# A change to a kernel

A Trainium2 kernel in raw Bass. Each change is traced through the code before it is run; then its result is given, and at the end why.

## The inputs

From the reference program:

~~~python
kernel_name = 'mk_metaformer_d1_conv_nchw2048_r4_ada68d'
_drawn_inputs = setup_inputs
def setup_inputs(seed: int=0):
    np.random.seed(seed)
    _w = jnp.asarray
    def _rec_inputs():
        import jax
        import jax.numpy as jnp
        _gk = jax.random.key(seed)
        x = -7.109e-05 + 0.9999 * jax.random.normal(jax.random.fold_in(_gk, 1), (8, 512, 16, 16), jnp.float32)
        return x
    x = _rec_inputs()
    def _L0_conv_setup():
        import jax, jax.numpy as jnp
        import numpy as np
        BN_EPS = 1e-05
        key = jax.random.key(seed)
        k1, k2 = jax.random.split(key)
        B, C, H, W = (8, 512, 16, 16)
        x = jax.random.normal(k1, (B, C, H, W), dtype=jnp.float32)
        cfc_w = jax.random.normal(k2, (C, 3), dtype=jnp.float32) * 0.1
        bn_w = jnp.ones((C,), dtype=jnp.float32)
        bn_b = jnp.zeros((C,), dtype=jnp.float32)
        return {'x': x, 'cfc_w': cfc_w, 'bn_w': bn_w, 'bn_b': bn_b}
    _L0_conv_all = _L0_conv_setup()
    _L0_conv_in = {k: v for k, v in _L0_conv_all.items() if k in ('cfc_w', 'bn_w', 'bn_b')}
    del _L0_conv_all
    def _L0_ffn_setup():
        import jax, jax.numpy as jnp
        import numpy as np
        def _glu(x, wg, wu, wd):
            return jax.nn.silu(x @ wg) * (x @ wu) @ wd
        key = jax.random.key(seed)
        ks = jax.random.split(key, 8)
        B, S, H, I, E = (4, 512, 512, 512, 8)
        s = 0.02
        return {'hidden_states': jax.random.normal(ks[0], (B, S, H), jnp.float32), 'router_w': jax.random.normal(ks[1], (E, H), jnp.float32) * s, 'w1': jax.random.normal(ks[2], (E, H, I), jnp.float32) * s, 'v1': jax.random.normal(ks[3], (E, H, I), jnp.float32) * s, 'w2': jax.random.normal(ks[4], (E, I, H), jnp.float32) * s, 'shared_gate': jax.random.normal(ks[5], (I, H), jnp.float32) * s, 'shared_up': jax.random.normal(ks[6], (I, H), jnp.float32) * s, 'shared_down': jax.random.normal(ks[7], (H, I), jnp.float32) * s}
    _L0_ffn_all = _L0_ffn_setup()
    _L0_ffn_in = {k: v for k, v in _L0_ffn_all.items() if k in ('router_w', 'w1', 'v1', 'w2', 'shared_gate', 'shared_up', 'shared_down')}
    del _L0_ffn_all
    return {'x': x, 'L0_conv_cfc_w': _L0_conv_in['cfc_w'], 'L0_conv_bn_w': _L0_conv_in['bn_w'], 'L0_conv_bn_b': _L0_conv_in['bn_b'], 'L0_ffn_router_w': _L0_ffn_in['router_w'], 'L0_ffn_w1': _L0_ffn_in['w1'], 'L0_ffn_v1': _L0_ffn_in['v1'], 'L0_ffn_w2': _L0_ffn_in['w2'], 'L0_ffn_shared_gate': _L0_ffn_in['shared_gate'], 'L0_ffn_shared_up': _L0_ffn_in['shared_up'], 'L0_ffn_shared_down': _L0_ffn_in['shared_down']}
def setup_inputs(seed=0):
    import zlib
    import numpy as np
    out = dict(_drawn_inputs(seed))
    spreads = {'L0_conv_bn_w': (1.0, 0.6), 'L0_conv_bn_b': (0.0, 0.522)}
    factors = {'L0_ffn_router_w': 2.829, 'L0_ffn_w1': 2.685}
    for name, (base, spread) in spreads.items():
        noise = np.random.default_rng([zlib.crc32(name.encode()), seed]).standard_normal(out[name].shape)
        drawn = base * np.exp(spread * noise) if base else spread * noise
        out[name] = jnp.asarray(drawn.astype(out[name].dtype))
    for name, factor in factors.items():
        out[name] = (out[name] * factor).astype(out[name].dtype)
    return out
~~~

## The kernel

This version passes the check below. Parts that the changes do not touch are left out, as marked.

~~~python
from contextlib import ExitStack
import concourse.bass as bass
from concourse import mybir
F32 = mybir.dt.float32
F32R = mybir.dt.float32r
BF16 = mybir.dt.bfloat16
I32 = mybir.dt.int32
U32 = mybir.dt.uint32
ALU = mybir.AluOpType
ACT = mybir.ActivationFunctionType
AX_X = mybir.AxisListType.X
ds = bass.ds
P = 128
LN_C_EPS = 1e-6
LN_T_EPS = 1e-5
BN_EPS = 1e-5
BIG = 2.0 ** 100
MEAN, STD, MAX = range(3)
GATE, UP, DOWN = range(3)
HI, LO = range(2)
RING = 4
SEARCH_FROM, SEARCH_TO = -24.0, 24.0
SEARCH_STEPS = 7
N_CONSTS = 12
FIELDS = 6
TPART = 16
BY_ACT = 768
BY_COPY = 8
EARLY_HI = 4
PREPARED_FIRST = 3
PREPARED = ((3,), (4,), (5,), (6, 7), (8,), (9,), (10, 11), (12,), (13,), (14,), (15,))
SPLIT_AFTER = (4, 5, 8)
GATES_AFTER = {6: 6, 8: 7}
STORED_GATES = range(2, 6)
SET_COL, SET2_COL, TOTAL_COL = range(3)
DUE_GU_COL, DUE_DOWN_COL, AT_COL, FIRST_COL, COLS = range(4, 9)
def program(nc, B, x_tok, conv_par, router, weights, xn_d, z_d, out):
    T, C = x_tok.shape
    TPB = T // B
    NT = T // P
    KC = C // P
    E = router.shape[1] // KC
    NSETS = weights.shape[0]
    NB = -(-(NT + E - 1) // RING) * RING
    NV = 3 * C
    SURE = (NT - 1) // RING * RING
    assert TPART * B == P and C == 512 and KC == 4 and TPB == 2 * P and NSETS == E + 1 and E == 8
    with ExitStack() as ctx:
        def sb(name, shape, dt=F32):
            return ctx.enter_context(nc.sbuf_tensor(name, shape, dt))
        def ps(name, shape, dt=F32):
            return ctx.enter_context(nc.psum_tensor(name, shape, dt))
        def sem(name):
            return ctx.enter_context(nc.semaphore(name))
        x_sb = sb("x_sb", [P, NT, C])
        w_parts = sb("w_parts", [P, 2, 3, 2, KC, C], F32R)
        w_raw = sb("w_raw", [P, 3, KC, C])
        xT = sb("xT", [P, RING, 2, KC, P], F32R)
        tiles = sb("tiles", [P, RING, C])
# ... lines 60 to 65 left out
        ident = sb("ident", [P, P])
# ... lines 67 to 78 left out
        eps = sb("eps", [P, 1])
        steps = sb("steps", [P, SEARCH_STEPS])
        logits_T = search_junk[0:2 * E, 0:2 * P].rearrange("p (a c) -> p a c", a=2)
        conv = sb("conv", [P, KC * 5])
# ... lines 83 to 101 left out
        warm = sb("warm", [P, 2])
# ... lines 103 to 109 left out
        GU = ps("GU", [P, 4, C])
        th = ps("th", [P, C])
        tx = ps("tx", [P, C])
        yb = ps("yb", [P, C])
        mb = ps("mb", [P, C])
        x_in = [sem(f"x_in{b}") for b in range(B)]
        conv_in = sem("conv_in")
        router_in = sem("router_in")
        w_in = [sem(f"w_in{k}") for k in range(3)]
        whi = sem("whi")
        wlo = sem("wlo")
        dve_own = sem("dve_own")
        pool_own = sem("pool_own")
# ... lines 123 to 148 left out
        gates_stored = sem("gates_stored")
# ... lines 150 to 152 left out
        warmed = sem("warmed")
        a_again = sem("a_again")
        x1_ready = sem("x1_ready")
        x1_measured = sem("x1_measured")
        x1_eps = sem("x1_eps")
        stats_b = sem("stats_b")
        rstd_b = sem("rstd_b")
        xn_ready = sem("xn_ready")
        xn_out = [sem(f"xn_out{u}") for u in range(RING)]
        tx_done = sem("tx_done")
        xhi = sem("xhi")
        xlo = sem("xlo")
        g_done = sem("g_done")
        u_done = sem("u_done")
        silu = sem("silu")
        hid_ready = sem("hid_ready")
# ... lines 169 to 189 left out
        RANKS, COUNTS = slice(0, NT * E), slice(NT * E, NT * E + E)
        SLOTS = slice(COUNTS.stop, COUNTS.stop + FIELDS * NB)
        block = ctx.enter_context(nc.Block(no_gpsimd_drain=True))
        def gate_rows(batch):
            return w_raw[:, DOWN, batch - STORED_GATES.start, :] if batch in STORED_GATES else mb[:, :]
        def routed_in(n):
            if n < 0:
                return (0, 1)
            held = PREPARED[n - 1][1:] if n else (2,)
            return held + PREPARED[n][:1]
        def tally(i):
            return (yb, mb)[i % 2][:, i:i + 1]
        def gu(parity, which):
            return GU[:, 2 * parity + which, :]
        def wset(q, k, part, kc):
            if isinstance(q, int):
                return w_parts[:, q, k, part, kc, :]
            return w_parts[:, ds(q, 1), k, part, kc, :].rearrange("p a c -> p (a c)")
        def stats_plane(s):
            return stats[:, :, :, s].rearrange("p b k -> p k b").unsqueeze(3).to_broadcast([P, KC, B, TPART])
        def spread_rows(of, to):
            return scratch[:, of * P:to * P].rearrange("p (s b r) -> p s b r", s=to - of, b=B)
        def tile_of(buf, t):
            if isinstance(t, int):
                return buf[:, t, :]
            return buf[:, ds(t, 1), :].rearrange("p a c -> p (a c)")
        def chosen_flat():
            at = 2 * NT * E + 2 * NT
            return rtmp[:, at:at + NT * E // 2].bitcast(BF16)
        def slot_matrices():
            inblk = scratch[:, 0:NT * P // 2].bitcast(BF16).rearrange("p (t s) -> p t s", s=P)
            sel = scratch[:, NT * P // 2:NT * (P + FIELDS * NB) // 2].bitcast(BF16).rearrange("p (t n) -> p t n", t=NT)
            return inblk, sel
        def table_entries(eng, c, cols):
            bounds = {SET_COL: (1, E), SET2_COL: (1, E), AT_COL: (1, E), TOTAL_COL: (NT, NB), FIRST_COL: (0, NB)}
            row = tab[0:1, c:c + 1, cols.start:cols.stop] if isinstance(c, int) else tab[0:1, ds(c, 1), cols.start:cols.stop]
            _, got = nc.values_load_multi_w_load_instructions(row.rearrange("p b c -> p (b c)"), engines=[eng.engine])
            return [nc.s_assert_within(v, *bounds[col]) if col in bounds else v for v, col in zip(got, cols)]
        def needed_blocks(eng):
            return table_entries(eng, 0, range(TOTAL_COL, TOTAL_COL + 1))[0]
        def groups(eng, step, last_two):
            needed = needed_blocks(eng)
            with eng.Fori(0, SURE // RING) as j:
                for u in range(RING):
                    step(j * RING + u, u, j, 0)
            with eng.Fori(0, (NB - SURE) // RING) as j:
                for u in range(RING):
                    b = j * RING + (SURE + u)
                    with eng.If(needed > b + 2):
                        step(b, u, j, SURE // RING)
                    with eng.If(needed == b + 2):
                        last_two(b, u, j, SURE // RING)
        @block.sync
        def _(sp):
            def load_w(q, k):
                src = weights[q, k] if isinstance(q, int) else weights[ds(q, 1), k, :, :].rearrange("a p n -> (a p) n")
                sp.dma_start(w_raw[:, k, :, :].rearrange("p k c -> p (k c)"), src).then_inc(w_in[k], 16)
            xv = x_tok.rearrange("(b t p) c -> b p t c", p=P, t=2)
            for b in range(B):
                sp.dma_start(x_sb[:, 2 * b:2 * b + 2, :], xv[b]).then_inc(x_in[b], 16)
            sp.dma_start(conv[:, :], conv_par).then_inc(conv_in, 16)
            sp.dma_start(router_w[:, :, :], router.rearrange("p (k e) -> p k e", k=KC)).then_inc(router_in, 16)
            for k in range(3):
                load_w(0, k)
            for k in (GATE, UP):
                sp.wait_ge(wlo, k + 1)
                load_w(1, k)
            def store_xn(t, u):
                sp.wait_ge(xn_ready, t + 1)
                sp.dma_start(xn_d[ds(t * P, P), :], tiles[:, u, :]).then_inc(xn_out[u], 16)
            def store_z(t):
                sp.wait_ge(y_used, t + 1)
                sp.dma_start(z_d[ds(t * P, P), :], tile_of(x_sb, t)).then_inc(z_out, 16)
            for t in range(PREPARED_FIRST):
                store_xn(t, t)
            for n in range(NT):
                for t in PREPARED[n] if n < len(PREPARED) else ():
                    store_xn(t, t % RING)
                if STORED_GATES.stop * 2 - 1 in (PREPARED[n] if n < len(PREPARED) else ()):
                    sp.wait_ge(wlo, 3)
                    sp.wait_ge(gate_used, STORED_GATES.stop * 2)
                    load_w(1, DOWN)
                store_z(n)
                if n - 1 in SPLIT_AFTER:
                    k = SPLIT_AFTER.index(n - 1)
                    sp.wait_ge(wlo, 3 + k + 1)
                    load_w(2, k)
            with sp.Fori(3, NSETS) as q:
                for k in range(3):
                    sp.wait_ge(wlo, q * 3 + (k - 2))
                    load_w(q, k)
        @block.gpsimd
        def _(pool):
            n_own = [0]
            def own(ins):
                n_own[0] += 1
                ins.then_inc(pool_own, 1)
                pool.wait_ge(pool_own, n_own[0])
# ... lines 288 to 306 left out
            def in_batch(compare, fill, base, step, tile):
                return pool.affine_select(out=tile[:, :, :], in_=tile[:, :, :], compare_op=compare, fill=fill, base=base,
                                          pattern=[[step, B], [0, TPART]], channel_multiplier=-1 if step > 0 else 1)
# ... lines 310 to 314 left out
            def token_rstd(b):
                pool.wait_ge(stats_a, b + 1)
                r, m = tok_rstd[:, 2 * b:2 * b + 2], tok_shift[:, 2 * b:2 * b + 2]
                pool.tensor_scalar(m, tok_mv[:, 2 * b:2 * b + 2, 0], -1.0, None, ALU.mult).then_inc(pool_own, 1)
                n_own[0] += 1
                own(pool.tensor_scalar(r, tok_mv[:, 2 * b:2 * b + 2, 1], LN_C_EPS, None, ALU.add))
                own(pool.tensor_tensor(r, r, powers[:, 0, 0:2], ALU.pow))
                pool.tensor_tensor(m, m, r, ALU.mult).then_inc(rstd_a, 1)
            def channel_std(b):
                pool.wait_ge(squares, 2 * (b + 1))
                own(pool.tensor_scalar(z[:, b, 2:4], z[:, b, 2:4], 1.0 / (TPB - 1), None, ALU.mult))
                pool.wait_ge(bank_measured, 2 * b + (1 if b < B - 1 else 0))
                own(pool.tensor_scalar(z[:, b, 0:2], stats[:, b, 0:2, STD], float(TPB) / (TPB - 1), None, ALU.mult))
                pool.tensor_tensor(stats[:, b, :, STD], z[:, b, :], powers[:, 1, 0:KC], ALU.pow).then_inc(std_done, 1)
# ... lines 329 to 340 left out
            def rstd_tile(t, u):
                pool.wait_ge(stats_b, t + 1)
                r = x1_rstd[:, u:u + 1]
                pool.tensor_tensor(r, x1_mv[:, u, 1:2], eps[:, 0:1], ALU.add).then_inc(x1_eps, 1)
                pool.wait_ge(x1_eps, t + 1)
                pool.tensor_tensor(r, r, powers[:, 0, 0:1], ALU.pow).then_inc(rstd_b, 1)
# ... lines 347 to 352 left out
            def rows(table, b):
                return bass.IndirectOffsetOnAxis(ap=table[:, b:b + 1], axis=0)
            def gather_x(b):
                pool.indirect_dma_start(xg[:, b % RING, :], None, xn_d[:, :], rows(tokidx, b)).then_inc(xg_in[b % RING], 16)
            def gather_z(b):
                pool.indirect_dma_start(zg[:, b % RING, :], None, z_d[:, :], rows(tokidx, b)).then_inc(zg_in[b % RING], 16)
            def scatter(b):
                pool.wait_ge(y_used, NT + b + 1)
                pool.indirect_dma_start(out[:, :], rows(scatidx, b), zg[:, b % RING, :], None,
                                        bounds_check=T - 1, oob_is_err=False).then_inc(o_out[b % RING], 16)
            def stored(b):
                pool.wait_ge(o_out[b % RING], 16 * (b // RING + 1))
# ... lines 365 to 374 left out
            def fetch_x(b):
                pool.wait_ge(tx_done, NT + b - RING + 1)
                gather_x(b)
# ... lines 378 to 400 left out
        def _(act):
            def split_hi(raw, hi):
                act.activation(hi, raw, ACT.Copy).then_inc(whi, 1)
            act.wait_ge(consts, N_CONSTS)
            act.activation(warm[:, 0:1], eps[:, 0:1], ACT.Sigmoid).then_inc(warmed, 1)
            def token_norm(b):
                act.wait_ge(rstd_a, b + 1)
                if b >= 2:
                    act.wait_ge(aT_ready, b - 1)
                for t in (2 * b, 2 * b + 1):
                    act.activation(tiles[:, t % RING, :], x_sb[:, t, :], ACT.Identity, bias=tok_shift[:, t:t + 1],
                                   scale=tok_rstd[:, t:t + 1]).then_inc(a_ready, 1)
# ... lines 413 to 431 left out
            def first_hi(c):
                k, kc = divmod(c, KC)
                if kc == 0:
                    act.wait_ge(w_in[k], 16)
                act.activation(w_parts[:, 0, k, HI, kc, :], w_raw[:, k, kc, :], ACT.Copy).then_inc(whi_first, 1)
            act.wait_ge(means_kept, 1)
            act.wait_ge(std_done, B)
            act.wait_ge(bank_measured, 2 * B)
            act.activation(spread_rows(BY_COPY, KC * 3), stats_plane(STD), ACT.Copy).then_inc(spread_act, 1)
            for c in range(EARLY_HI):
                first_hi(c)
# ... lines 443 to 452 left out
            def norm_a(t, u):
                if t >= RING:
                    act.wait_ge(xn_out[u], 16 * (t // RING))
                    act.wait_ge(tx_done, t - RING + 1)
                bias, scale = (v[:, t:t + 1] if isinstance(t, int) else v[:, ds(t, 1)] for v in (tok_shift, tok_rstd))
                act.activation(tiles[:, u, :], tile_of(x_sb, t), ACT.Identity, bias=bias, scale=scale).then_inc(a_again, 1)
            def x_hi(n, slot):
                act.wait_ge(tx_done, n + 1)
                act.activation(xT[:, slot, HI, :, :], tx[:, :].rearrange("p (k t) -> p k t", k=KC), ACT.Copy).then_inc(xhi, 1)
            def silu_gate(n, parity):
                act.wait_ge(g_done, n + 1)
                act.activation(hidden[:, parity, :], gu(parity, GATE), ACT.Silu).then_inc(silu, 1)
            def h_hi(n, parity):
                act.wait_ge(th_done, n + 1)
                act.activation(hT[:, parity, HI, :, :], th[:, :].rearrange("p (k t) -> p k t", k=KC), ACT.Copy).then_inc(hhi, 1)
            norm_a(0, 0)
            norm_a(1, 1)
            norm_a(2, 2)
            norm_a(3, 3)
            act.wait_ge(z_ready, 1)
            act.activation(gates[:, :, :], z[:, :, :], ACT.Sigmoid, scale=-1.0).then_inc(g_ready, 1)
            act.wait_ge(wlo, 3)
            for b in STORED_GATES:
                act.wait_ge(gates_spread, b)
                act.activation(gate_rows(b), th[:, :], ACT.Copy).then_inc(gates_stored, 1)
            act.activation(warm[:, 1:2], eps[:, 0:1], ACT.Silu).then_inc(warmed, 1)
            def keep_logits(t):
                act.wait_ge(logits, t + 1)
                act.activation(logits_T[:, t % 2, :], th[0:2 * E, 0:P], ACT.Copy).then_inc(logits_kept, 1)
            x_hi(0, 0)
            x_hi(1, 1)
            silu_gate(0, 0)
            keep_logits(0)
            x_hi(2, 2)
            keep_logits(1)
            for n in range(NT - 1):
# ... lines 489 to 518 left out
            def next_set(entries):
                due_gu, due_down, at, first = entries
                for ks, due in (((GATE, UP), due_gu), ((DOWN,), due_down)):
                    with act.If(due > 0):
                        act.wait_ge(y_done if ks == (DOWN,) else u_done, first + NT)
                        for k in ks:
                            act.wait_ge(w_in[k], at * 16 + 32)
                            split_hi(w_raw[:, k, :, :], w_parts[:, ds((at + 1) % 2, 1), k, HI, :, :].rearrange("p a k c -> p (a k) c"))
            def step(b, u, j, base):
                h_hi(b + NT, u % 2)
                x_hi(b + (NT + 2), u % 2)
                silu_gate(b + (NT + 1), 1 - u % 2)
                next_set(table_entries(act, b + 1, range(DUE_GU_COL, FIRST_COL + 1)))
            def last_two(b, u, j, base):
                h_hi(b + NT, u % 2)
                silu_gate(b + (NT + 1), 1 - u % 2)
                h_hi(b + (NT + 1), 1 - u % 2)
# ... lines 536 to 539 left out
        def _(dve):
            n_own = [0]
            def note(ins):
                n_own[0] += 1
                ins.then_inc(dve_own, 1)
            def settle():
                dve.wait_ge(dve_own, n_own[0])
            def own(ins):
                note(ins)
                settle()
            dve.wait_ge(iotas, 2)
            dve.tensor_scalar(pidx_i[:, 1:2], pidx_i[:, 1:2], TPART - 1, None, ALU.bitwise_and).then_inc(dve_own, 1)
            n_own[0] += 1
            own(dve.tensor_copy(iota_f[:, :], iota_i[:, :]))
            own(dve.tensor_copy(pidx[:, :], pidx_i[:, :]))
            dve.tensor_scalar(tile_start[:, :], iota_f[:, 0:NT], float(P), None, ALU.mult).then_inc(dve_own, 1)
            dve.tensor_scalar(rev8[:, :], iota_f[:, 0:E], -1.0, float(E), ALU.mult, ALU.add).then_inc(dve_own, 1)
            n_own[0] += 2
# ... lines 558 to 561 left out
            def banks(b):
                return GU[:, 2 * (b % 2):2 * (b % 2) + 2, :].rearrange("p a (h t) -> p a h t", t=TPB)
            def first_bank(b):
                dve.wait_ge(aT_ready, b + 1)
                for k in range(2):
                    note(dve.bn_stats(bn_parts[:, 2 + k, :], banks(b)[:, 0, k, :]))
                settle()
                for k in range(2):
                    note(dve.bn_aggr(stats[:, b, k, 0:2], bn_parts[:, 2 + k, :]))
                dve.tensor_reduce(stats[:, b, 0:2, MAX], banks(b)[:, 0, :, :], AX_X, ALU.max).then_inc(bank_measured, 1)
                settle()
            def second_bank(b):
                dve.wait_ge(squares, 2 * (b + 1))
                dve.tensor_reduce(stats[:, b, 2:4, MAX], banks(b)[:, 1, :, :], AX_X, ALU.max).then_inc(bank_measured, 1)
            def measure(tokens, channels):
                dve.wait_ge(x_in[tokens], 16)
                for h in range(2):
                    note(dve.bn_stats(bn_parts[:, h, :], x_sb[:, 2 * tokens + h, :]))
                if channels is not None:
                    dve.wait_ge(aT_ready, channels + 1)
                    for k in range(2):
                        note(dve.bn_stats(bn_parts[:, 2 + k, :], banks(channels)[:, 0, k, :]))
                settle()
                for h in range(2):
                    note(dve.bn_aggr(tok_mv[:, 2 * tokens + h, :], bn_parts[:, h, :]))
                dve.engine_nop().then_inc(stats_a, 1)
                if channels is not None:
                    for k in range(2):
                        note(dve.bn_aggr(stats[:, channels, k, 0:2], bn_parts[:, 2 + k, :]))
                    dve.tensor_reduce(stats[:, channels, 0:2, MAX], banks(channels)[:, 0, :, :], AX_X, ALU.max).then_inc(bank_measured, 1)
                    second_bank(channels)
                settle()
# ... lines 594 to 602 left out
            own(dve.tensor_copy(router_parts[:, :, HI, :], router_w[:, :, :]))
            dve.tensor_tensor(router_parts[:, :, LO, :], router_w[:, :, :], router_parts[:, :, HI, :].bitcast(F32), ALU.subtract).then_inc(router_ready, 1)
            dve.wait_ge(means, 2 * B)
            dve.tensor_scalar(stats[:, :, 2:4, MEAN], neg_mean[:, :, :], -1.0, None, ALU.mult).then_inc(means_kept, 1)
            dve.tensor_copy(spread_rows(0, KC), stats_plane(MAX)).then_inc(spread_ready, 1)
            dve.wait_ge(means_kept, 1)
            dve.tensor_copy(spread_rows(KC, 2 * KC), stats_plane(MEAN)).then_inc(spread_ready, 1)
            low, cnt, thr, v1, m2, cand, ahead = (search[:, i:i + 1] for i in (0, 1, 3, 4, 6, 7, 8))
            by_dve = NV - BY_ACT
            V = GU[:, :, :].rearrange("p a c -> p (a c)")
            V_dve, slices = V[:, 0:by_dve], V[:, by_dve:by_dve + P]
            junk = search_junk[:, 0:by_dve]
            dve.tensor_scalar(thr, low, steps[:, 0:1], None, ALU.add).then_inc(thr_ready, 1)
            dve.wait_ge(v_ready, 1)
            dve.wait_ge(thr_ready, 1)
            for i in range(SEARCH_STEPS):
                own(dve.tensor_scalar(junk, V_dve, thr, float((BY_ACT + 1 - NV) / 2), ALU.is_le, ALU.add, accum_out=cnt))
                dve.wait_ge(sign_summed, i + 1)
                dve.tensor_scalar(counts_bf[:, 0:1], cnt, -2.0, sign_sum[:, 0:1], ALU.mult, ALU.is_gt).then_inc(below, 1)
                if i:
# ... lines 623 to 634 left out
            def least_of_batch(n, least, mine):
                dve.tensor_tensor_reduce(folded, slices, pen, 1.0, 3e38, ALU.add, ALU.min, mine).then_inc(least_ready, 1)
                dve.wait_ge(least_spread, n)
                own(dve.tensor_tensor_reduce(folded, tx[:, (n - 1) * P:n * P], others_f, 1.0, 3e38, ALU.add, ALU.min, least))
# ... lines 639 to 648 left out
            dve.wait_ge(medians_ready, 1)
            cw = conv[:, 0:KC * 3].unsqueeze(1).to_broadcast([P, B, KC * 3])
            medians = tx[:, 2 * P:3 * P].rearrange("p (b r) -> p b r", b=B)[:, :, 0:1]
            own(dve.tensor_tensor(stats_tmp[:, :, :], stats_f, medians.to_broadcast([P, B, KC * 3]), ALU.subtract))
            own(dve.tensor_tensor(stats_f, stats_tmp[:, :, :], stats_tmp[:, :, :], ALU.mult))
            own(dve.tensor_tensor(stats_f, stats_f, stats_tmp[:, :, :], ALU.mult))
            dve.wait_ge(conv_in, 16)
            own(dve.tensor_tensor(stats_tmp[:, :, :], stats_f, cw, ALU.mult))
            own(dve.tensor_reduce(z[:, :, :], stats_tmp[:, :, :].rearrange("p b (k s) -> p b k s", s=3), AX_X, ALU.add))
            bnw = conv[:, 3 * KC:4 * KC].unsqueeze(1).to_broadcast([P, B, KC])
            bnb = conv[:, 4 * KC:5 * KC].unsqueeze(1).to_broadcast([P, B, KC])
            own(dve.scalar_tensor_tensor(out=z[:, :, :], in0=z[:, :, :], scalar=-1.0 / (1.0 + BN_EPS) ** 0.5, in1=bnw, op0=ALU.mult, op1=ALU.mult))
            dve.tensor_tensor(z[:, :, :], z[:, :, :], bnb, ALU.subtract).then_inc(z_ready, 1)
            def gate_tile(t, u, batch):
                buf, xt = tiles[:, u, :], tile_of(x_sb, t)
                dve.wait_ge(a_again, t + 1)
                if batch in STORED_GATES:
                    dve.wait_ge(gates_stored, batch - STORED_GATES.start + 1)
                else:
                    dve.wait_ge(gates_spread, batch + 1 if batch > 1 else 1 + batch * (len(STORED_GATES) + 1))
                dve.tensor_tensor(buf, buf, gate_rows(batch), ALU.mult).then_inc(gate_used, 1)
                dve.wait_ge(gate_used, t + 1)
                dve.tensor_tensor(xt, xt, buf, ALU.add).then_inc(x1_ready, 1)
                dve.wait_ge(z_ready, 1)
                dve.wait_ge(x1_ready, t + 1)
                dve.bn_stats(bn_parts[:, u, :], xt).then_inc(x1_measured, 1)
                dve.wait_ge(z_ready, 1)
                dve.wait_ge(x1_measured, t + 1)
                dve.bn_aggr(x1_mv[:, u, :], bn_parts[:, u, :]).then_inc(stats_b, 1)
            def norm_tile(t, u):
                dve.wait_ge(rstd_b, t + 1)
                dve.tensor_scalar(tiles[:, u, :], tile_of(x_sb, t), x1_mv[:, u, 0:1], x1_rstd[:, u:u + 1], ALU.subtract, ALU.mult).then_inc(xn_ready, 1)
            def x_lo(n, slot):
                dve.wait_ge(xhi, n + 1)
                dve.tensor_tensor(xT[:, slot, LO, :, :], tx[:, :].rearrange("p (k t) -> p k t", k=KC),
                                  xT[:, slot, HI, :, :].bitcast(F32), ALU.subtract).then_inc(xlo, 1)
            def take_logits(n, bank):
                tiles_in = routed_in(n - 1)
                first, many = tiles_in[0], len(tiles_in)
                dve.wait_ge(logits_turned, tiles_in[-1] + 1)
                dve.tensor_copy(logit_parts[:, first:first + many, :],
                                bank[:, 0:many * 2 * E].rearrange("p (t e) -> p t e", t=many)).then_inc(logits_used, 1)
            def h_lo(n, parity):
                dve.wait_ge(hhi, n + 1)
                dve.tensor_tensor(hT[:, parity, LO, :, :], th[:, :].rearrange("p (k t) -> p k t", k=KC),
                                  hT[:, parity, HI, :, :].bitcast(F32), ALU.subtract).then_inc(hlo, 1)
            def gated(n, parity):
                dve.wait_ge(silu, n + 1)
                dve.wait_ge(u_done, n + 1)
                dve.tensor_tensor(hidden[:, parity, :], hidden[:, parity, :], gu(parity, UP), ALU.mult).then_inc(hid_ready, 1)
            def add_shared(t):
                dve.wait_ge(y_done, t + 1)
                xt = tile_of(x_sb, t)
                dve.tensor_tensor(xt, xt, yb[:, :], ALU.add).then_inc(y_used, 1)
            def lo_of(k, at):
                dve.wait_ge(whi, at * 3 + (k + 1))
                dve.wait_ge(wlo, at * 3 + (k + 3))
                if isinstance(at, int):
                    lo, hi = (w_parts[:, (at + 1) % 2, k, part, :, :] for part in (LO, HI))
                else:
                    lo, hi = (w_parts[:, ds((at + 1) % 2, 1), k, part, :, :].rearrange("p a k c -> p (a k) c") for part in (LO, HI))
                dve.tensor_tensor(lo, w_raw[:, k, :, :], hi.bitcast(F32), ALU.subtract).then_inc(wlo, 1)
            gate_tile(0, 0, 0)
            gate_tile(1, 1, 0)
            norm_tile(0, 0)
            norm_tile(1, 1)
            x_lo(0, 0)
            gate_tile(2, 2, 1)
            x_lo(1, 1)
            norm_tile(2, 2)
            gated(0, 0)
            x_lo(2, 2)
            for n, prepared in enumerate(PREPARED):
# ... lines 722 to 738 left out
            def carve(space, at, *widths):
                cuts = [at + sum(widths[:i]) for i in range(len(widths) + 1)]
                return [space[:, i:j] for i, j in zip(cuts, cuts[1:])]
            def by_tile(v):
                return v.rearrange("p (t e) -> p t e", e=E)
            TE = NT * E
# ... lines 745 to 755 left out
            def choose():
                dve.wait_ge(logits_used, len(PREPARED) + 1)
                for u in range(RING):
                    dve.wait_ge(xn_out[u], 16 * (NT // RING))
                own(dve.tensor_tensor(L, logit_parts[:, :, 0:E], logit_parts[:, :, E:2 * E], ALU.add))
                own(dve.tensor_reduce(mx, L, AX_X, ALU.max))
                dve.tensor_scalar(route_w[:, :], mx, -1.0, None, ALU.mult).then_inc(w_ready, 1)
                own(dve.tensor_tensor(score, L, mx.unsqueeze(2).to_broadcast(inT), ALU.is_equal))
                rev = rev8[:, :].unsqueeze(1).to_broadcast(inT)
                own(dve.tensor_tensor(score, score, rev, ALU.mult))
                own(dve.tensor_reduce(best, score, AX_X, ALU.max))
                dve.tensor_tensor(chosen, best.unsqueeze(2).to_broadcast(inT), rev, ALU.is_equal).then_inc(chosen_ready, 1)
# ... lines 768 to 783 left out
            def place():
                dve.tensor_tensor(inblk, iota_f[:, :].unsqueeze(1).to_broadcast([P, NT, P]),
                                  slot_bj[:, 1, :].unsqueeze(2).to_broadcast([P, NT, P]), ALU.is_equal).then_inc(sel_ready, 1)
                own(dve.tensor_tensor(blk, iota_f[:, 0:NB].unsqueeze(1).to_broadcast([P, NT, NB]),
                                      slot_bj[:, 0, :].unsqueeze(2).to_broadcast([P, NT, NB]), ALU.is_equal))
# ... lines 789 to 801 left out
            def slot_tables():
                dve.wait_ge(slots_done, 1)
                S = mb[:, SLOTS].rearrange("p (f b) -> p f b", f=FIELDS)
# ... lines 805 to 820 left out
            def block_experts():
                own(dve.tensor_tensor(c3, end_e.unsqueeze(1).to_broadcast(be), bidx.unsqueeze(2).to_broadcast(be), ALU.is_le))
                own(dve.tensor_reduce(e_b, c3, AX_X, ALU.add))
                own(dve.tensor_scalar(e_b, e_b, float(E - 1), None, ALU.min))
                own(dve.tensor_tensor(oh, iota_f[0:1, 0:E].unsqueeze(1).to_broadcast(be), e_b.unsqueeze(2).to_broadcast(be), ALU.is_equal))
                own(dve.tensor_tensor(c3, oh, first_e.unsqueeze(1).to_broadcast(be), ALU.mult))
                own(dve.tensor_reduce(first_b, c3, AX_X, ALU.add))
                own(dve.tensor_tensor(c3, oh, n_e.unsqueeze(1).to_broadcast(be), ALU.mult))
                own(dve.tensor_reduce(nblk_b, c3, AX_X, ALU.add))
# ... lines 830 to 847 left out
            def add_routed(n, b, u, count, bank=yb):
                dve.wait_ge(y_done, n + 1)
                dve.wait_ge(zg_in[u], count)
                dve.scalar_tensor_tensor(out=zg[:, u, :], in0=bank[:, :], scalar=slotinfo[:, 2, ds(b, 1)], in1=zg[:, u, :],
                                         op0=ALU.mult, op1=ALU.add).then_inc(y_used, 1)
# ... lines 853 to 880 left out
            def step(b, u, j, base):
                h_lo(b + NT, u % 2)
                x_lo(b + (NT + 2), u % 2)
                gated(b + (NT + 1), 1 - u % 2)
                due_gu, due_down, at = table_entries(dve, b + 1, range(DUE_GU_COL, AT_COL + 1))
                with dve.If(due_gu > 0):
                    lo_of(GATE, at)
                add_routed(b + NT, b, u, j * 16 + 16 * (base + 1))
                with dve.If(due_gu > 0):
                    lo_of(UP, at)
                with dve.If(due_down > 0):
                    lo_of(DOWN, at)
            def last_two(b, u, j, base):
                h_lo(b + NT, u % 2)
                gated(b + (NT + 1), 1 - u % 2)
                h_lo(b + (NT + 1), 1 - u % 2)
                add_routed(b + NT, b, u, j * 16 + 16 * (base + 1))
                add_routed(b + (NT + 1), b + 1, (u + 1) % RING, j * 16 + 16 * (base + 1 + (u + 1) // RING), mb)
# ... lines 899 to 904 left out
        def _(pe):
            pe.wait_ge(consts, N_CONSTS)
            def keep_warm(n, bank=th):
                for _ in range(n):
                    pe.matmul(bank[:, :], ones_bf[:, :], ones_bf[:, 0:1].to_broadcast([P, C]), start=True, stop=True)
            for b in range(B):
# ... lines 911 to 914 left out
                for h in range(2):
                    t = 2 * b + h
                    pe.wait_ge(a_ready, t + 1)
                    for k in range(KC):
                        last = pe.transpose(aT[:, k, h * P:(h + 1) * P], tiles[:, t % RING, k * P:(k + 1) * P], ident[:, :])
                last.then_inc(aT_ready, 1)
            keep_warm(9)
            pe.wait_ge(squares, 2 * B)
            pe.wait_ge(bank_measured, 2 * B)
            V = GU[:, :, :].rearrange("p a c -> p (a c)")
# ... lines 925 to 931 left out
            pe.wait_ge(std_done, B)
            pe.transpose(V[:, NV - BY_ACT:NV - BY_ACT + P], stats_rows[:, :, :].rearrange("p b r -> p (b r)"), ident[:, :]).then_inc(v_ready, 1)
            mates = same_batch[:, :, :].rearrange("p b r -> p (b r)")
            for i in range(SEARCH_STEPS):
                pe.wait_ge(below, i + 1)
                pe.matmul(tally(i), mates, counts_bf[:, 0:1], start=True, stop=True).then_inc(n_below, 1)
                keep_warm(4)
            def to_all(to, column):
                return pe.transpose(tx[:, to * P:(to + 1) * P], search[:, column:column + 1].to_broadcast([P, P]), ident[:, :])
# ... lines 941 to 943 left out
            pe.wait_ge(v1_counted, 1)
            pe.matmul(tally(SEARCH_STEPS), mates, counts_bf[:, 1:2], start=True, stop=True).then_inc(n_upto_v1, 1)
            pe.wait_ge(least_ready, 2)
            to_all(1, 10).then_inc(least_spread, 1)
            pe.wait_ge(median_ready, 1)
            to_all(2, 7).then_inc(medians_ready, 1)
            keep_warm(9)
            def spread_gate(b):
                if b == 0:
                    pe.wait_ge(g_ready, 1)
                elif b in STORED_GATES:
                    pe.wait_ge(gates_stored, b - STORED_GATES.start)
                elif b == STORED_GATES.stop:
                    pe.wait_ge(gate_used, 4)
                else:
                    pe.wait_ge(gate_used, 2 * b)
                bank = th if b in STORED_GATES else mb
                for k in range(KC):
                    last = pe.transpose(bank[:, k * P:(k + 1) * P], gates[:, b, k:k + 1].to_broadcast([P, P]), ident[:, :])
                last.then_inc(gates_spread, 1)
            def transpose_x(n, src):
                if not (isinstance(n, int) and n == 0):
                    pe.wait_ge(xlo, n)
                for k in range(KC):
                    last = pe.transpose(tx[:, k * P:(k + 1) * P], src[:, k * P:(k + 1) * P], ident[:, :])
                last.then_inc(tx_done, 1)
            def transpose_h(n, parity):
                pe.wait_ge(hid_ready, n + 1)
                for k in range(KC):
                    last = pe.transpose(th[:, k * P:(k + 1) * P], hidden[:, parity, k * P:(k + 1) * P], ident[:, :])
                last.then_inc(th_done, 1)
            def product(dst, left, q, k, amid=None):
                i = 0
                for kc in range(KC):
                    for lp, wp in ((HI, HI), (HI, LO), (LO, HI)):
                        last = pe.matmul(dst, left[:, lp, kc, :], wset(q, k, wp, kc), start=(i == 0), stop=(i == 3 * KC - 1))
                        i += 1
                    if kc == 1 and amid:
                        amid()
                return last
            def gate_product(n, slot, parity, q, before, amid=None):
                pe.wait_ge(wlo, before + 1)
                pe.wait_ge(xlo, n + 1)
                product(gu(parity, GATE), xT[:, slot], q, GATE, amid).then_inc(g_done, 1)
            def up_product(n, slot, parity, q, before):
                pe.wait_ge(wlo, before + 2)
                product(gu(parity, UP), xT[:, slot], q, UP).then_inc(u_done, 1)
            def down_product(n, parity, q, before, amid=None):
                pe.wait_ge(wlo, before + 3)
                pe.wait_ge(hlo, n + 1)
                product(yb[:, :], hT[:, parity], q, DOWN, amid).then_inc(y_done, 1)
            def route(t, slot):
                pe.wait_ge(xlo, t + 1)
                if t == 0:
                    pe.wait_ge(gates_stored, len(STORED_GATES))
                else:
                    pe.wait_ge(logits_kept, t)
                for kc in range(KC):
                    for lp in (HI, LO):
                        last = pe.matmul(th[0:2 * E, 0:P], router_parts[:, kc, :, :].rearrange("p h e -> p (h e)"), xT[:, slot, lp, kc, :],
                                         start=(kc == 0 and lp == HI), stop=(kc == KC - 1 and lp == LO))
                last.then_inc(logits, 1)
            def turn_logits(n, bank):
                for i, t in enumerate(routed_in(n - 1)):
                    pe.wait_ge(logits_kept, t + 1)
                    pe.transpose(bank[:, i * 2 * E:(i + 1) * 2 * E], logits_T[:, t % 2, :], ident[0:2 * E, 0:2 * E]).then_inc(logits_turned, 1)
            def prepare(t):
                pe.wait_ge(xn_ready, t + 1)
                transpose_x(t, tiles[:, t % RING, :])
            pe.wait_ge(router_ready, 1)
            spread_gate(0)
            for b in STORED_GATES:
                spread_gate(b)
                keep_warm(1, yb)
            spread_gate(1)
            keep_warm(2, yb)
            prepare(0)
            prepare(1)
            gate_product(0, 0, 0, 0, 0)
            route(0, 0)
            up_product(0, 0, 0, 0, 0)
            prepare(2)
            route(1, 1)
            for n, prepared in enumerate(PREPARED):
                first, second = prepared[0], prepared[1:]
# ... lines 1029 to 1047 left out
            def rank():
                pe.wait_ge(chosen_ready, 1)
                oh = chosen_flat()
                pe.matmul(mb[:, RANKS], upper[:, :], oh, start=True, stop=False)
                pe.matmul(mb[:, COUNTS], ones_bf[:, :], oh[:, 0:E], start=False, stop=False)
                for i in range(NT):
                    after = NT - (i == 0) - i
                    last = pe.matmul(mb[:, (i + 1) * E:(i + 1 + after) * E].rearrange("p (t e) -> p t e", e=E), ones_bf[:, :],
                                     oh[:, i * E:(i + 1) * E].unsqueeze(1).to_broadcast([P, after, E]),
                                     start=False, stop=(i == NT - 1))
                last.then_inc(rank_done, 1)
            def fill_slots():
                inblk, sel = slot_matrices()
                pe.wait_ge(sel_ready, 1 + FIELDS)
                for i in range(NT):
                    last = pe.matmul(mb[:, SLOTS], inblk[:, i, :], sel[:, i, :], start=(i == 0), stop=(i == NT - 1))
                last.then_inc(slots_done, 1)
            n = len(PREPARED)
            gate_product(n + 1, 0, 0, 0, 0, lambda: turn_logits(n, tx))
# ... lines 1067 to 1091 left out
            def step(b, u, j, base):
                n = b + NT
                ahead = (u + 2) % RING
                at, after = table_entries(pe, b, range(SET_COL, SET2_COL + 1))
                gate_product(n + 1, 1 - u % 2, 1 - u % 2, after % 2, after * 3)
                transpose_h(n, u % 2)
                pe.wait_ge(xg_in[ahead], j * 16 + 16 * (base + 1 + (u + 2) // RING))
                transpose_x(n + 2, xg[:, ahead, :])
                up_product(n + 1, 1 - u % 2, 1 - u % 2, after % 2, after * 3)
                down_product(n, u % 2, at % 2, at * 3)
            def last_two(b, u, j, base):
                n = b + NT
                at, after = table_entries(pe, b, range(SET_COL, SET2_COL + 1))
                gate_product(n + 1, 1 - u % 2, 1 - u % 2, after % 2, after * 3)
                transpose_h(n, u % 2)
                up_product(n + 1, 1 - u % 2, 1 - u % 2, after % 2, after * 3)
                down_product(n, u % 2, at % 2, at * 3, lambda: transpose_h(n + 1, 1 - u % 2))
                pe.wait_ge(wlo, after * 3 + 3)
                pe.wait_ge(hlo, n + 2)
                product(mb[:, :], hT[:, 1 - u % 2], after % 2, DOWN).then_inc(y_done, 1)
            pe.wait_ge(tables, 1)
            groups(pe, step, last_two)
def kernel(x, L0_conv_cfc_w, L0_conv_bn_w, L0_conv_bn_b, L0_ffn_router_w, L0_ffn_w1, L0_ffn_v1, L0_ffn_w2,
# ... lines 1115 to 1119 left out
    batch, chans, height, width = x.shape
    kc = chans // P
    def chunks(a):
        a = np.asarray(a).reshape(kc, P, -1)
        return np.ascontiguousarray(a.transpose(1, 0, 2)).reshape(P, -1)
# ... lines 1125 to 1133 left out
    ins = [nc.dram_tensor(n, a.shape, F32, kind="ExternalInput").ap() for n, a in arrays.items()]
    xn_d = nc.dram_tensor("xn_d", x_tok.shape, F32).ap()
    z_d = nc.dram_tensor("z_d", x_tok.shape, F32).ap()
    out = nc.dram_tensor("out", x_tok.shape, F32, kind="ExternalOutput").ap()
# ... lines 1138 to 1142 left out
~~~

## The check

Each version is built for the chip and then run in the instruction-level simulator with its race detector on. The run must end, and the outputs must be finite and agree with the reference within bounds. A version can fail by a data race, a semaphore race, a deadlock, NaN or inf, wrong values, a read of memory that it has not written, or a refusal by the build. The simulator fills memory that was never written with NaN and refuses most reads of bytes that still belong to an earlier tile.

## Change 1, to the kernel above

~~~diff
--- before.py
+++ after.py
@@ -113,6 +113,7 @@
         yb = ps("yb", [P, C])
         mb = ps("mb", [P, C])
         x_in = [sem(f"x_in{b}") for b in range(B)]
+        x_first = sem("x_first")
         conv_in = sem("conv_in")
         router_in = sem("router_in")
         w_in = [sem(f"w_in{k}") for k in range(3)]
@@ -159,6 +160,9 @@
         rstd_b = sem("rstd_b")
         xn_ready = sem("xn_ready")
         xn_out = [sem(f"xn_out{u}") for u in range(RING)]
+        tx_half = sem("tx_half")
+        xhi_half = sem("xhi_half")
+        xlo_half = sem("xlo_half")
         tx_done = sem("tx_done")
         xhi = sem("xhi")
         xlo = sem("xlo")
@@ -245,7 +249,9 @@
                 src = weights[q, k] if isinstance(q, int) else weights[ds(q, 1), k, :, :].rearrange("a p n -> (a p) n")
                 sp.dma_start(w_raw[:, k, :, :].rearrange("p k c -> p (k c)"), src).then_inc(w_in[k], 16)
             xv = x_tok.rearrange("(b t p) c -> b p t c", p=P, t=2)
-            for b in range(B):
+            sp.dma_start(x_sb[:, 0, :], xv[0][:, 0, :]).then_inc(x_first, 16)
+            sp.dma_start(x_sb[:, 1, :], xv[0][:, 1, :]).then_inc(x_in[0], 16)
+            for b in range(1, B):
                 sp.dma_start(x_sb[:, 2 * b:2 * b + 2, :], xv[b]).then_inc(x_in[b], 16)
             sp.dma_start(conv[:, :], conv_par).then_inc(conv_in, 16)
             sp.dma_start(router_w[:, :, :], router.rearrange("p (k e) -> p k e", k=KC)).then_inc(router_in, 16)
@@ -471,15 +477,19 @@
             norm_a(3, 3)
             act.wait_ge(z_ready, 1)
             act.activation(gates[:, :, :], z[:, :, :], ACT.Sigmoid, scale=-1.0).then_inc(g_ready, 1)
+            act.activation(warm[:, 1:2], eps[:, 0:1], ACT.Silu).then_inc(warmed, 1)
             act.wait_ge(wlo, 3)
             for b in STORED_GATES:
                 act.wait_ge(gates_spread, b)
-                act.activation(gate_rows(b), th[:, :], ACT.Copy).then_inc(gates_stored, 1)
-            act.activation(warm[:, 1:2], eps[:, 0:1], ACT.Silu).then_inc(warmed, 1)
+                act.activation(gate_rows(b), (th, tx)[b % 2][:, :], ACT.Copy).then_inc(gates_stored, 1)
             def keep_logits(t):
                 act.wait_ge(logits, t + 1)
                 act.activation(logits_T[:, t % 2, :], th[0:2 * E, 0:P], ACT.Copy).then_inc(logits_kept, 1)
-            x_hi(0, 0)
+            for half in range(2):
+                act.wait_ge(tx_half if half == 0 else tx_done, 1)
+                ks = slice(2 * half, 2 * half + 2)
+                act.activation(xT[:, 0, HI, ks, :], (th, tx)[half][:, :].rearrange("p (k t) -> p k t", k=KC)[:, ks, :],
+                               ACT.Copy).then_inc(xhi_half if half == 0 else xhi, 1)
             x_hi(1, 1)
             silu_gate(0, 0)
             keep_logits(0)
@@ -574,8 +584,8 @@
                 dve.wait_ge(squares, 2 * (b + 1))
                 dve.tensor_reduce(stats[:, b, 2:4, MAX], banks(b)[:, 1, :, :], AX_X, ALU.max).then_inc(bank_measured, 1)
             def measure(tokens, channels):
-                dve.wait_ge(x_in[tokens], 16)
                 for h in range(2):
+                    dve.wait_ge(x_first if tokens == 0 and h == 0 else x_in[tokens], 16)
                     note(dve.bn_stats(bn_parts[:, h, :], x_sb[:, 2 * tokens + h, :]))
                 if channels is not None:
                     dve.wait_ge(aT_ready, channels + 1)
@@ -613,6 +623,10 @@
             V_dve, slices = V[:, 0:by_dve], V[:, by_dve:by_dve + P]
             junk = search_junk[:, 0:by_dve]
             dve.tensor_scalar(thr, low, steps[:, 0:1], None, ALU.add).then_inc(thr_ready, 1)
+            dve.wait_ge(conv_in, 16)
+            cw_ks = conv[:, 0:KC * 3].rearrange("p (k s) -> p k s", s=3)
+            own(dve.tensor_tensor(cw_ks, cw_ks, conv[:, 3 * KC:4 * KC].unsqueeze(2).to_broadcast([P, KC, 3]), ALU.mult))
+            own(dve.tensor_scalar(cw_ks, cw_ks, -1.0 / (1.0 + BN_EPS) ** 0.5, None, ALU.mult))
             dve.wait_ge(v_ready, 1)
             dve.wait_ge(thr_ready, 1)
             for i in range(SEARCH_STEPS):
@@ -652,14 +666,11 @@
             own(dve.tensor_tensor(stats_tmp[:, :, :], stats_f, medians.to_broadcast([P, B, KC * 3]), ALU.subtract))
             own(dve.tensor_tensor(stats_f, stats_tmp[:, :, :], stats_tmp[:, :, :], ALU.mult))
             own(dve.tensor_tensor(stats_f, stats_f, stats_tmp[:, :, :], ALU.mult))
-            dve.wait_ge(conv_in, 16)
             own(dve.tensor_tensor(stats_tmp[:, :, :], stats_f, cw, ALU.mult))
             own(dve.tensor_reduce(z[:, :, :], stats_tmp[:, :, :].rearrange("p b (k s) -> p b k s", s=3), AX_X, ALU.add))
-            bnw = conv[:, 3 * KC:4 * KC].unsqueeze(1).to_broadcast([P, B, KC])
             bnb = conv[:, 4 * KC:5 * KC].unsqueeze(1).to_broadcast([P, B, KC])
-            own(dve.scalar_tensor_tensor(out=z[:, :, :], in0=z[:, :, :], scalar=-1.0 / (1.0 + BN_EPS) ** 0.5, in1=bnw, op0=ALU.mult, op1=ALU.mult))
             dve.tensor_tensor(z[:, :, :], z[:, :, :], bnb, ALU.subtract).then_inc(z_ready, 1)
-            def gate_tile(t, u, batch):
+            def mix_tile(t, u, batch):
                 buf, xt = tiles[:, u, :], tile_of(x_sb, t)
                 dve.wait_ge(a_again, t + 1)
                 if batch in STORED_GATES:
@@ -669,12 +680,17 @@
                 dve.tensor_tensor(buf, buf, gate_rows(batch), ALU.mult).then_inc(gate_used, 1)
                 dve.wait_ge(gate_used, t + 1)
                 dve.tensor_tensor(xt, xt, buf, ALU.add).then_inc(x1_ready, 1)
+            def measure_tile(t, u):
+                xt = tile_of(x_sb, t)
                 dve.wait_ge(z_ready, 1)
                 dve.wait_ge(x1_ready, t + 1)
                 dve.bn_stats(bn_parts[:, u, :], xt).then_inc(x1_measured, 1)
                 dve.wait_ge(z_ready, 1)
                 dve.wait_ge(x1_measured, t + 1)
                 dve.bn_aggr(x1_mv[:, u, :], bn_parts[:, u, :]).then_inc(stats_b, 1)
+            def gate_tile(t, u, batch):
+                mix_tile(t, u, batch)
+                measure_tile(t, u)
             def norm_tile(t, u):
                 dve.wait_ge(rstd_b, t + 1)
                 dve.tensor_scalar(tiles[:, u, :], tile_of(x_sb, t), x1_mv[:, u, 0:1], x1_rstd[:, u:u + 1], ALU.subtract, ALU.mult).then_inc(xn_ready, 1)
@@ -709,10 +725,15 @@
                     lo, hi = (w_parts[:, ds((at + 1) % 2, 1), k, part, :, :].rearrange("p a k c -> p (a k) c") for part in (LO, HI))
                 dve.tensor_tensor(lo, w_raw[:, k, :, :], hi.bitcast(F32), ALU.subtract).then_inc(wlo, 1)
             gate_tile(0, 0, 0)
-            gate_tile(1, 1, 0)
+            mix_tile(1, 1, 0)
             norm_tile(0, 0)
+            measure_tile(1, 1)
+            for half in range(2):
+                dve.wait_ge(xhi_half if half == 0 else xhi, 1)
+                ks = slice(2 * half, 2 * half + 2)
+                dve.tensor_tensor(xT[:, 0, LO, ks, :], (th, tx)[half][:, :].rearrange("p (k t) -> p k t", k=KC)[:, ks, :],
+                                  xT[:, 0, HI, ks, :].bitcast(F32), ALU.subtract).then_inc(xlo_half if half == 0 else xlo, 1)
             norm_tile(1, 1)
-            x_lo(0, 0)
             gate_tile(2, 2, 1)
             x_lo(1, 1)
             norm_tile(2, 2)
@@ -947,17 +968,18 @@
             to_all(1, 10).then_inc(least_spread, 1)
             pe.wait_ge(median_ready, 1)
             to_all(2, 7).then_inc(medians_ready, 1)
-            keep_warm(9)
+            keep_warm(5)
             def spread_gate(b):
                 if b == 0:
                     pe.wait_ge(g_ready, 1)
                 elif b in STORED_GATES:
-                    pe.wait_ge(gates_stored, b - STORED_GATES.start)
+                    if b >= STORED_GATES.start + 2:
+                        pe.wait_ge(gates_stored, b - STORED_GATES.start - 1)
                 elif b == STORED_GATES.stop:
                     pe.wait_ge(gate_used, 4)
                 else:
                     pe.wait_ge(gate_used, 2 * b)
-                bank = th if b in STORED_GATES else mb
+                bank = (th, tx)[b % 2] if b in STORED_GATES else mb
                 for k in range(KC):
                     last = pe.transpose(bank[:, k * P:(k + 1) * P], gates[:, b, k:k + 1].to_broadcast([P, P]), ident[:, :])
                 last.then_inc(gates_spread, 1)
@@ -994,9 +1016,7 @@
                 product(yb[:, :], hT[:, parity], q, DOWN, amid).then_inc(y_done, 1)
             def route(t, slot):
                 pe.wait_ge(xlo, t + 1)
-                if t == 0:
-                    pe.wait_ge(gates_stored, len(STORED_GATES))
-                else:
+                if t:
                     pe.wait_ge(logits_kept, t)
                 for kc in range(KC):
                     for lp in (HI, LO):
@@ -1014,12 +1034,21 @@
             spread_gate(0)
             for b in STORED_GATES:
                 spread_gate(b)
-                keep_warm(1, yb)
+                keep_warm(1 + (b == STORED_GATES.start), yb)
+            keep_warm(5, yb)
             spread_gate(1)
             keep_warm(2, yb)
-            prepare(0)
-            prepare(1)
-            gate_product(0, 0, 0, 0, 0)
+            pe.wait_ge(gates_stored, len(STORED_GATES))
+            pe.wait_ge(xn_ready, 1)
+            for half in range(2):
+                for k in (2 * half, 2 * half + 1):
+                    last = pe.transpose((th, tx)[half][:, k * P:(k + 1) * P], tiles[:, 0, k * P:(k + 1) * P], ident[:, :])
+                last.then_inc(tx_half if half == 0 else tx_done, 1)
+            pe.wait_ge(wlo, 2)
+            for i in range(8):
+                pe.matmul(yb[:, 0:2 * P], wset(0, GATE, HI, i % KC)[:, 0:P], wset(0, UP, HI, i % KC)[:, 0:2 * P], start=True, stop=True)
+            pe.wait_ge(xlo_half, 1)
+            product(gu(0, GATE), xT[:, 0], 0, GATE, lambda: prepare(1)).then_inc(g_done, 1)
             route(0, 0)
             up_product(0, 0, 0, 0, 0)
             prepare(2)
~~~

### Trace

1. Hunks in order.
 - Four new semaphores: `x_first`, `tx_half`, `xhi_half`, `xlo_half`.
 - SP: batch 0's load becomes two DMAs into `x_sb[:, 0]` and `x_sb[:, 1]`.
 - ACT: the Silu warm-up moves before `wait_ge(wlo, 3)`; stored-gate copies read `(th, tx)[b % 2]`; `x_hi(0, 0)` becomes two halves, `th` columns 0:256 and `tx` columns 256:512.
 - DVE `measure`: a wait per tile.
 - DVE: `conv[:, 0:12]` is scaled in place by the BN weight and constant; the later scaling of `z` goes.
 - DVE: `gate_tile` splits into `mix_tile` and `measure_tile`; the first calls are reordered and `x_lo(0, 0)` becomes two halves.
 - PE: `keep_warm(9)` becomes 5; `spread_gate` alternates `th`/`tx` with new waits; `route(0)` loses its `gates_stored` wait; the first transpose and gate product are inlined, with `prepare(1)` amid and eight warm matmuls into `yb`.

2. Input load. `x_sb[:, 0, :]` and `xv[0][:, 0, :]` are both [128, 512]. Does anything read tile 0 after only `x_in[0]`? `measure` waits `x_first` for tokens 0, h 0, and `x_in[0]` for h 1, each to 16 with its own semaphore. The Trainium skill's DMA page says only the full 16 means landed; one semaphore per DMA satisfies that. ACT's `token_norm(0)` waits `rstd_a`, which Pool raises after `stats_a`, which DVE raises after both waits. Both tiles are covered.

3. Convolution weights. `conv_in` reaches 16 before the first in-place operation, and each is under `own`, so it completes before the next. `cw_ks` is [128, 4, 3] as (k s); the reduction later uses `"p b (k s) -> p b k s", s=3`, the same layout. The broadcast is `conv[:, 12:16]` indexed by k. The old result was sum(stats·cw)·bnw·c − bnb; the new is sum(stats·(cw·bnw·c)) − bnb: equal up to rounding. The sign −1 remains in c and `ACT.Sigmoid, scale=-1.0` is unchanged. `z` is reduced under `own`, then read by the subtraction. Both operands are SBUF; the values agree. The conv DMA waits on nothing, so the earlier wait cannot stall.

4. Stored gates, PE and ACT. PE order is b = 0, 2, 3, 4, 5, 1, so `gates_spread` goes 1 (b=0, `mb`), 2 (b=2, `th`), 3 (b=3, `tx`), 4 (b=4, `th`), 5 (b=5, `tx`), 6 (b=1, `mb`).
 - ACT waits `gates_spread` ≥ b: 2, 3, 4, 5, matching the bank read each time.
 - b=4 waits `gates_stored` ≥ 4−2−1 = 1: the `th` copy of b=2 is done. b=5 waits ≥ 2: the `tx` copy of b=3 is done.
 - b=2 and b=3 have no such wait. What was last read in `tx`? The medians, `tx[:, 2P:3P]`, by a DVE operation under `own`, before `z_ready`; ACT waits `z_ready` before `g_ready`; PE waits `g_ready` in `spread_gate(0)`. `th` was last written by PE's own `keep_warm`. While ACT reads one bank PE writes the other or `yb`, so no PSUM bank conflict follows (the PSUM page makes same bank and quadrant the condition).

5. `spread_gate(1)` waits `gate_used` ≥ 2. Is that reachable? DVE runs `gate_tile(0)` (gates_spread ≥ 1, raised first) then `mix_tile(1)`, both reading `mb`, before anything needing the later PE work. It is met, and `mb` is overwritten after both reads. DVE's batch 1 wait is `1 + 1*5` = 6, which b=1 raises.

6. First transpose. PE waits `gates_stored` ≥ 4, so both banks' copies have finished, then `xn_ready` ≥ 1. Half 0: k 0, 1 into `th`, `tx_half` = 1. Half 1: k 2, 3 into `tx`, `tx_done` = 1. ACT waits `tx_half`, writes HI chunks 0:2, raises `xhi_half`; waits `tx_done` ≥ 1, writes chunks 2:4, `xhi` = 1. DVE waits `xhi_half`, reads `th` and HI, raises `xlo_half`; then `xhi` ≥ 1, `xlo` = 1. Slices of `th`, `tx` and `xT` agree at [128, 2, 128]. ACT may read `tx` while DVE reads `th`: different banks. The totals of `tx_done`, `xhi`, `xlo` are one each, as for the former tile 0, so later counts hold.

7. Reuse of these banks. `route(0, 0)` writes `th[0:16, 0:128]` with no `gates_stored` wait: PE already waited for 4, and `xlo` ≥ 1 puts it after both half reads, since DVE's `th` read came before in the `xlo_half` wait as well. `transpose_x(1)` writes all of `tx` after `wait_ge(xlo, 1)`: DVE has read `tx`, and ACT's read preceded `xhi`. Closed.

8. The split gate product. PE waits `wlo` ≥ 2 and `xlo_half` ≥ 1. `product` does kc 0, 1 from chunks 0:2, calls `amid` after kc 1, and only then reads chunks 2, 3. Does anything order those? `prepare(1)` contains `wait_ge(xlo, 1)`, which follows DVE's second half. So kc 2, 3 are written. The interposed transposes target `tx`, not GU bank 0, so the accumulation bits there survive. GU bank 0's earlier readers (such as the search on DVE) come before the DVE steps behind `xlo_half`.

9. Deadlock inside `amid`. It needs `xn_ready` ≥ 2, from DVE `norm_tile(1, 1)`, now after the half x_lo's. Those need ACT's halves, which need only `tx_half` and `tx_done` = 1, both raised before the product. `norm_tile(1)` needs `rstd_b` 2, from `stats_b` 2, from `measure_tile(1, 1)`, issued earlier. No cycle. Next, ACT `x_hi(1, 1)` waits `tx_done` 2 from `amid`; `silu_gate(0)` waits `g_done` 1; `keep_logits(0)` waits `route(0)`; then `x_hi(2)` needs `prepare(2)`, which needs `xn_ready` 3 and `xlo` 2. DVE supplies these by `gate_tile(2)`, `x_lo(1)` and `norm_tile(2)`, none waiting on `silu`. Closed.

10. `mix_tile`/`measure_tile`. `measure_tile(0)` precedes `mix_tile(1)`; x1_ready counts 1 then 2, x1_measured 1 then 2. `norm_tile(0)` overwrites `tiles[:, 0]` after the wait `x1_ready` ≥ 1 and after `rstd_b` ≥ 1. `norm_tile(1)` follows `wait_ge(x1_ready, 2)`. `tiles` and `bn_parts` slots differ by u, so the interleaving is harmless.

11. Warm matmuls. They read HI of GATE and UP and write `yb[:, 0:256]`, 8 times with start. `up_product` takes `wlo` ≥ 2 as its only guard for the same UP HI and LO bytes, and `gate_product` takes ≥ 1 for GATE, so HI is written. Operands are both F32R in SBUF, output 256 fp32 in one bank. `yb` tallies were consumed before `g_ready`. The next `down_product` opens with start. The w_parts set 0 rewrite waits on later PE counters such as `u_done`; the Trainium skill's TensorE page says matmuls complete in program order.

12. Silu warm-up: it reads `eps`, writes `warm[:, 1:2]`, still the second `warmed` increment on ACT. Unprinted waits on `warmed` are not judged; it only becomes earlier. ACT's `wait_ge(wlo, 3)` still guards `w_raw[:, DOWN]` before the gate copies overwrite it.

13. Weighing. No fault remains on the printed lines. The riskiest new access is the read of `xT` chunks 2 and 3 in the split product, closed by `pe.wait_ge(xlo, n)` with n = 1 inside `prepare(1)`. The next riskiest, `spread_gate(3)` over the medians in `tx`, closes through `g_ready`. The forecast is a pass.

Verdict before the run: it passes the check (chance of passing: 85 in 100).

### Result

The version passed the check. It also gave the right result on a Trainium2 chip.

## Why change 1 passed

A near version failed with a data race:

~~~text
PsumBankConflict: PSUM bank conflict (core 0): Activation READ(tx) and the earlier PE WRITE(tx) both use PSUM bank 5, partitions 0-31, and nothing orders them: the earlier instruction is PE instruction #172 and engine Activation is only synchronized with PE instructions through #170.
Prior Instruction I-4559 :  PE Matmult out=[dt.float32@tx_set+384:[[512, 128], [1, 128]]] in=[dt.float32@ident_set:[[128, 128], [1, 128]], dt.float32@tiles_set+384:[[2048, 128], [1, 128]]] start_tensor_calc=True stop_tensor_calc=True is_transpose=True tile_size=(128, 128) tile_position=(0, 0)  update:S[tx_done]++1
[cut]
~~~

From that version to this one:

~~~diff
--- before.py
+++ after.py
@@ -489,5 +489,5 @@
                 act.wait_ge(tx_half if half == 0 else tx_done, 1)
                 ks = slice(2 * half, 2 * half + 2)
-                act.activation(xT[:, 0, HI, ks, :], tx[:, :].rearrange("p (k t) -> p k t", k=KC)[:, ks, :],
+                act.activation(xT[:, 0, HI, ks, :], (th, tx)[half][:, :].rearrange("p (k t) -> p k t", k=KC)[:, ks, :],
                                ACT.Copy).then_inc(xhi_half if half == 0 else xhi, 1)
             x_hi(1, 1)
@@ -732,5 +732,5 @@
                 dve.wait_ge(xhi_half if half == 0 else xhi, 1)
                 ks = slice(2 * half, 2 * half + 2)
-                dve.tensor_tensor(xT[:, 0, LO, ks, :], tx[:, :].rearrange("p (k t) -> p k t", k=KC)[:, ks, :],
+                dve.tensor_tensor(xT[:, 0, LO, ks, :], (th, tx)[half][:, :].rearrange("p (k t) -> p k t", k=KC)[:, ks, :],
                                   xT[:, 0, HI, ks, :].bitcast(F32), ALU.subtract).then_inc(xlo_half if half == 0 else xlo, 1)
             norm_tile(1, 1)
@@ -989,6 +989,4 @@
                 for k in range(KC):
                     last = pe.transpose(tx[:, k * P:(k + 1) * P], src[:, k * P:(k + 1) * P], ident[:, :])
-                    if k == 1 and isinstance(n, int) and n == 0:
-                        last.then_inc(tx_half, 1)
                 last.then_inc(tx_done, 1)
             def transpose_h(n, parity):
@@ -1042,5 +1040,9 @@
             keep_warm(2, yb)
             pe.wait_ge(gates_stored, len(STORED_GATES))
-            prepare(0)
+            pe.wait_ge(xn_ready, 1)
+            for half in range(2):
+                for k in (2 * half, 2 * half + 1):
+                    last = pe.transpose((th, tx)[half][:, k * P:(k + 1) * P], tiles[:, 0, k * P:(k + 1) * P], ident[:, :])
+                last.then_inc(tx_half if half == 0 else tx_done, 1)
             pe.wait_ge(wlo, 2)
             for i in range(8):
~~~

The easiest place to break was the split copy of tile 0. ACT starts on chunks 0 and 1 at `tx_half` while PE still transposes chunks 2 and 3. In the near version both halves lay in `tx`, and `tx_half` was raised after k == 1.

The message fits that exactly. The PE write is at `tx_set+384`, which is chunk k = 3, with `update:S[tx_done]++1`, instruction #172. ACT was synchronized only through #170, the write that raises `tx_half`. The columns read and written differ, but the bank is the same: bank 5. The PSUM page gives the rule: two engines on one bank and quadrant collide, whatever the address.

Here `(th, tx)[half]` in the PE loop, in ACT's activation and in DVE's subtraction puts half 0 in `th`, another bank. The copies of chunks 0 and 1 can therefore overlap the transposes of chunks 2 and 3. `th` is free because PE waits `gates_stored` for all four gate copies first, which also lets `route(0, 0)` drop that wait.

The `tx` half is read only after `tx_done`. The next writer of `tx` is `prepare(1)`, whose `wait_ge(xlo, n)` with n = 1 follows both readers.

The trace in hindsight. The forecast was right. Step 6 decided it by putting half 0 in `th` and half 1 in `tx`, but it weighed only ACT on `tx` against DVE on `th`. It never set ACT's read at `tx_half` against PE's second-half transposes, the pair the near version failed on. Step 13 ranked two other accesses as riskiest.

Step 4 is false where it says PE "writes the other or `yb`" while ACT copies: `spread_gate(1)` waits on `gate_used`, not `gates_stored`, so PE may write `mb` too. That is again a different bank.

Step 11 rests partly on left-out lines for the `yb` tally readers and the early `w_parts` rewrites. The passing run settles these for the simulator, and the chip gave the right result.

To carry over. When a transpose is split so that a reader may start on the first half, check that the half still being written is in another PSUM bank; disjoint columns of one bank still conflict.
